# A change to a kernel

A Trainium2 kernel in raw Bass. Each change is traced through the code before it is run; then its result is given, and at the end why.

## The inputs

From the reference program:

~~~python
kernel_name = 'mk_xattn_ffn_d2_seqx_r8_758b27'
~~~

The reference program's inputs, by name, type and shape:

~~~text
x: float32 [32, 64, 512]
ctx_4096: float32 [32, 64, 512]
L0_ffn_lora_A: float32 [8, 16, 512]
L0_ffn_lora_B: float32 [8, 512, 16]
L0_ffn_W: float32 [512, 512]
L0_ffn_bias: float32 [512]
L0_ffn_lora_weights: float32 [8]
L1_xattn_Wq: float32 [512, 512]
L1_xattn_bq: float32 [512]
L1_xattn_Wk: float32 [512, 128]
L1_xattn_bk: float32 [128]
L1_xattn_Wv: float32 [512, 128]
L1_xattn_bv: float32 [128]
L1_xattn_Wo: float32 [512, 512]
L1_xattn_bo: float32 [512]
L1_ffn_gate_w: float32 [512, 8]
L1_ffn_up_w: float32 [512, 1024]
L1_ffn_down_w: float32 [1024, 512]
L1_ffn_fc1_w: float32 [512, 256]
L1_ffn_fc2_w: float32 [256, 512]
L1_ffn_expert_w: float32 [256, 256]
L1_ffn_ln_gamma: float32 [512]
L1_ffn_ln_beta: float32 [512]
~~~

## The kernel

This version passes the check below. Parts that the changes do not touch are left out, as marked.

~~~python
from contextlib import ExitStack
import concourse.bass as bass
import numpy as np
from concourse import mybir
ALU = mybir.AluOpType
ACT = mybir.ActivationFunctionType
AX = mybir.AxisListType
F32 = mybir.dt.float32
F32R = mybir.dt.float32r
BF16 = mybir.dt.bfloat16
P = 128
BATCHES, SEQ, D = 32, 64, 512
TOKENS = BATCHES * SEQ
NT = TOKENS // P
DC = D // P
TOP = 8
ADAPT, RANK = 8, 16
LORA_SCALE = 32 / RANK
NKV, GROUPS, HD = 8, 4, 16
KVW = NKV * HD
PAIRS = NKV // 2
INNER, LAT, EXPERTS = 1024, 256, 8
IC = INNER // P
EPS = 1e-5
REMOVED = -3.0e38
REMOVED_BELOW = -1.0e38
Q0, K0, V0, W0, DFT = 0, P, 3 * P, 7 * P, 9 * P
ICORR0, IOUT0, SEL0, FIRST = 0, 256, 384, 896
IDENT0, HEAD0, ONES0, HALF0, EPS0, SMALL = 896, 1024, 1032, 1064, 1065, 1066
def transform(n, inputs, swapped):
    h = n // 2
    m = np.zeros((inputs, n))
    s = np.arange(inputs)
    for f in range(h + 1):
        m[:, f] = np.cos(2 * np.pi * ((f * s) % n) / n)
    for f in range(1, h):
        m[:, h + f] = -np.sin(2 * np.pi * ((f * s) % n) / n)
    return np.roll(m, h, axis=1) if swapped else m
# ... lines 39 to 52 left out
def constants():
    dft = np.zeros((P, DFT))
    ends = lambda m: np.concatenate([m[:SEQ - 1], m[SEQ - 1:].sum(0, keepdims=True)])
    small = np.zeros((P, SMALL))
# ... lines 57 to 65 left out
        small[:, IOUT0 + SEQ * j:IOUT0 + SEQ * (j + 1)] = inverse(2 * SEQ, SEQ, j, -1)
    small[:, IDENT0:IDENT0 + P] = np.eye(P)
    small[:, HEAD0:HEAD0 + NKV] = np.repeat(np.eye(NKV), HD, axis=0)
    small[:, ONES0:ONES0 + 2 * HD] = np.kron(np.eye(2), np.ones((SEQ, HD)))
    for p in range(PAIRS):
        for h in range(2):
            small[2 * p + h, SEL0 + P * p + SEQ * h:SEL0 + P * p + SEQ * (h + 1)] = 1.0
    small[:, HALF0], small[:, EPS0] = -0.5, EPS
    return dft.astype(np.float32), small.astype(np.float32)
def wait(eng, sem, value):
    if not (isinstance(value, int) and value <= 0):
        eng.wait_ge(sem, value)
def build(nc, x, ctx_in, lora_a, lora_b, w0, b0, lora_w, wq, bq, wk, bk, wv, bv, wo, bo,
# ... lines 79 to 82 left out
    x2_rows = nc.dram_tensor("x2_rows", [TOKENS, D], F32, kind="Internal").ap()
    with ExitStack() as ctx:
        def sb(name, shape, dt=F32, stack=ctx):
            return stack.enter_context(nc.sbuf_tensor(name, shape, dt))
        def sem(name):
            return ctx.enter_context(nc.semaphore(name))
        bank = [ctx.enter_context(nc.psum_tensor(f"bank{i}", [P, 512], F32)) for i in range(6)]
        wide = ctx.enter_context(nc.psum_tensor("wide", [P, 1024], F32))
        bank += [wide[:, 0:512], wide[:, 512:1024]]
        small = sb("small", [P, SMALL - FIRST])
        selb = sb("selb", [NKV, PAIRS * P], BF16)
        ident = small[:, IDENT0 - FIRST:IDENT0 - FIRST + P]
        head_of = small[:, HEAD0 - FIRST:HEAD0 - FIRST + NKV]
        ones_bd = small[:, ONES0 - FIRST:ONES0 - FIRST + 2 * HD]
        half, eps = (small[:, c - FIRST:c - FIRST + 1] for c in (HALF0, EPS0))
        bq_all = sb("bq_all", [P, D])
        bkv_all = sb("bkv_all", [P, 2 * KVW])
        bo_all = sb("bo_all", [P, D])
        gamma_all = sb("gamma_all", [P, D])
        beta_all = sb("beta_all", [P, D])
# ... lines 103 to 123 left out
        xn1, qf, x2 = sb("xn1", [P, D]), sb("qf", [P, D]), sb("x2", [P, D])
# ... lines 125 to 133 left out
        first = one("first", [P, FIRST])
# ... lines 135 to 151 left out
        bn2, mv2, va2, rs2 = one("bn2", [P, 6]), one("mv2", [P, 2]), one("va2", [P, 1]), one("rs2", [P, 1])
        pass1.close()
        down_h, down_l = sb("down_h", [P, IC * D], F32R), sb("down_l", [P, IC * D], F32R)
        qt_h, qt_l = sb("qt_h", [P, D], F32R), sb("qt_l", [P, D], F32R)
        qt_b = sb("qt_b", [P, D], BF16)
        kt_h, kt_l = sb("kt_h", [P, P], F32R), sb("kt_l", [P, P], F32R)
        kbd_h, kbd_l = sb("kbd_h", [P, 2, D], F32R), sb("kbd_l", [P, 2, D], F32R)
        kbd_b = sb("kbd_b", [P, 2, D], BF16)
        gmax = sb("gmax", [P, GROUPS * NKV])
        ngm = sb("ngm", [NKV, GROUPS * P], BF16)
        probs = sb("probs", [P, 2, PAIRS, GROUPS * SEQ])
        vbd = sb("vbd", [P, 2, PAIRS, 2, HD])
        y = sb("y", [P, GROUPS, 2, SEQ])
        y_h, y_l = sb("y_h", [P, D], F32R), sb("y_l", [P, D], F32R)
        x2_res, x3, x3b, x3c, xn4 = (sb(n, [P, D]) for n in ("x2_res", "x3", "x3b", "x3c", "xn4"))
        t4_h, t4_l = sb("t4_h", [P, D], F32R), sb("t4_l", [P, D], F32R)
        logits, lg, rw = sb("logits", [P, EXPERTS]), sb("lg", [P, TOP]), sb("rw", [P, 1])
        stage2 = sb("stage2", [P, INNER + 2 * D])
        act2, routed, z = stage2[:, 0:INNER], stage2[:, INNER:INNER + D], stage2[:, INNER + D:]
        ht_h, ht_l = sb("ht_h", [P, D], F32R), sb("ht_l", [P, D], F32R)
        bn4, mv4, va4, rs4 = (sb(n, [P, w]) for n, w in (("bn4", 6), ("mv4", 2), ("va4", 1), ("rs4", 1)))
        bn5, mv5, va5, rs5 = (sb(n, [P, w]) for n, w in (("bn5", 6), ("mv5", 2), ("va5", 1), ("rs5", 1)))
        SEMS = """stage2_in stage2_hi stage2_lo vbd_zero
            tile_loaded ctx2_loaded res2_loaded out_stored
            bn3_s mv3_s va3_s rs3_s xn3_s bn4_s mv4_s va4_s rs4_s xn4_s bn5_s mv5_s va5_s rs5_s zn_s
            ct_ps ct_hi ct_lo kv_ps kv_s qx_ps qx_hi qx_lo qy_ps q_s
            qkt_ps kt_hi kt_lo qt_hi qt_lo qt_bs kbd_s vbd_s g_ps gmax_s gmt_ps ngm_s s_ps probs_s
            pv_ps den_s y_s y_hi y_lo wo_ps x2b_s x3_s x3b_s x3c_s
            t4_ps t4_hi t4_lo u_ps relu_s h_s gate_ps lg_s top_s rw_s rt_out_ps routed_s
            ht_ps ht_hi ht_lo dn_ps z_s zg_s o_s
            const_in dft_loaded first_in merge_in lora_in bcast_in stage_in dft_hi dft_lo sel_ready gate_split
            bt_ps coef_ready bt_ready ext_ps ext_ready ef_ps ef_ready w0_ps w0_hi w0_lo rt_ps rt_hi rt_lo
            fct_ps fct_ready stage_hi stage_lo
            x_loaded ctx_loaded res_loaded bn1_s mv1_s va1_s rs1_s xn1_s x_hi x_lo c_hi c_lo
            q_ps qf_s k_ps prod_s v_ps vf_s corr_ps tops_s rep_s shift_s exp_s mask_s sum_s inv_s wgt_s
            wt_ps wt_hi wt_lo wf_ps prod2_s o_ps x1_s bn2_s mv2_s va2_s rs2_s xn2_s x1b_s
            xt_ps xt_hi xt_lo ffn_ps x2_s x2_stored""".split()
        S = {name: sem(name) for name in SEMS}
        block = ctx.enter_context(nc.Block())
        def rows(dram, t):
            return dram[bass.ts(t, P), :]
        LEAD, PEELED = 3, 4
        def pass1_loop(eng, body, peeled=lambda i: None):
            for i in range(-LEAD, PEELED):
                body(i)
                peeled(i)
            with eng.Fori(PEELED, NT - LEAD - 1) as i:
                body(i)
            for i in range(NT - LEAD - 1, NT + 1):
                body(i)
                peeled(i)
        W_BANK, V_BANK = (3, 0), (1, 2, 3, 0)
        def live(t):
            return not isinstance(t, int) or 0 <= t < NT
        def min_tiles(n, t):
            return n * (min(t, NT) if isinstance(t, int) else t)
        LEAD2 = 4
        EARLY = NT - 2
        def early(i, later=0):
            return isinstance(i, int) and i == EARLY + later
        def turned_bank(t, bank_of_ctx):
            first_tile = isinstance(t, int) and t == 0
            return bank[(1 if first_tile else 7) if bank_of_ctx else (4 if first_tile else 5)]
        def down_staged(i):
            return isinstance(i, int) and i < 3 - LEAD2
        def pass2_loop(eng, body, peeled=lambda i: None):
            for i in range(1 - LEAD2, 2):
                body(i)
                peeled(i)
            with eng.Fori(2, NT - LEAD2) as i:
                body(i)
            for i in range(NT - LEAD2, NT + 1):
                body(i)
# ... lines 225 to 231 left out
        WEIGHTS = {
# ... lines 233 to 239 left out
        STAGED = {i: n + 1 for n, i in enumerate(WEIGHTS)}
        LANDED = {i: 16 * sum(len(w[0]) for k, w in WEIGHTS.items() if k <= i) for i in WEIGHTS}
        def staged_before(i):
            return isinstance(i, int) and i - 1 in WEIGHTS
        @block.sync
        def _(sp):
            sp.dma_start(small[:], small_in[:, FIRST:SMALL]).then_inc(S["const_in"], 16)
            sp.dma_start(x_in[:], rows(x_rows, 0)).then_inc(S["x_loaded"], 16)
            sp.dma_start(stage[0][:, 0:DFT], dft_in).then_inc(S["dft_loaded"], 16)
            sp.dma_start(ctx_t[:], rows(ctx_rows, 0)).then_inc(S["ctx_loaded"], 16)
            sp.dma_start(first[:], small_in[:, 0:FIRST]).then_inc(S["first_in"], 16)
            def load2(t):
                if live(t):
                    if isinstance(t, int) and t < 2:
                        sp.wait_ge(S["x2_stored"], 16 * (t + 1))
                        sp.wait_ge(S["xn1_s"], NT)
                        sp.wait_ge(S["c_lo"], NT)
                    wait(sp, S["qx_ps"], t)
                    sp.dma_start(xn3[:], rows(x2_rows, t)).then_inc(S["tile_loaded"], 16)
                    wait(sp, S["ct_ps"], t)
                    sp.dma_start(ctx2[:], rows(ctx_rows, t)).then_inc(S["ctx2_loaded"], 16)
            def body(i):
# ... lines 262 to 268 left out
                if live(t):
                    sp.wait_ge(S["x2_s"], t + 1)
                    sp.dma_start(rows(x2_rows, t), x2[:]).then_inc(S["x2_stored"], 16)
                if early(i, 1):
                    load2(1)
# ... lines 274 to 281 left out
            def peeled(i):
                if i == -3:
                    sp.dma_start(w0_raw[:], w0.rearrange("(c p) d -> p c d", p=P)).then_inc(S["lora_in"], 16)
                    sp.dma_start(a_raw[:], lora_a.rearrange("n r d -> (n r) d")).then_inc(S["lora_in"], 16)
                    for c in range(DC):
                        sp.dma_start(b_raw[:, c, :].rearrange("p (n r) -> p n r", n=ADAPT),
                                     lora_b[:, c * P:(c + 1) * P, :].rearrange("n o r -> o n r")
                                     ).then_inc(S["lora_in"], 16)
                    for n in range(ADAPT):
                        sp.dma_start(coef[n * RANK:(n + 1) * RANK, :],
                                     lora_w[n:n + 1].rearrange("(a b) -> a b", a=1).to_broadcast([RANK, 1])
                                     ).then_inc(S["lora_in"], 16)
                    sp.dma_start(b0_all[:], b0.rearrange("(a n) -> a n", a=1).to_broadcast([P, D])
                                 ).then_inc(S["bcast_in"], 16)
                if i == -2:
                    sp.dma_start(ex_raw[:], expert_w.rearrange("(c p) n -> p c n", p=P)).then_inc(S["merge_in"], 16)
                    sp.dma_start(fc2_raw[:], fc2_w.rearrange("(c p) n -> p c n", p=P)).then_inc(S["merge_in"], 16)
                    sp.dma_start(fc1_raw[:], fc1_w.rearrange("(c p) n -> p c n", p=P)).then_inc(S["merge_in"], 16)
                    sp.dma_start(gate_raw[:], gate_w.rearrange("(c p) n -> p c n", p=P)).then_inc(S["merge_in"], 16)
                    for tile, dram in ((bq_all[:], bq), (bkv_all[:, 0:KVW], bk), (bkv_all[:, KVW:2 * KVW], bv),
                                       (bo_all[:], bo), (gamma_all[:], gamma), (beta_all[:], beta)):
                        sp.dma_start(tile, dram.rearrange("(a n) -> a n", a=1).to_broadcast([P, tile.shape[1]])
                                     ).then_inc(S["bcast_in"], 16)
                if i in WEIGHTS:
                    sp.wait_ge(S["dft_lo"], 1)
                    wait(sp, S["stage_lo"], 2 * (STAGED[i] - 1))
                    for tile, dram in WEIGHTS[i][0]:
                        sp.dma_start(tile, dram).then_inc(S["stage_in"], 16)
            pass1_loop(sp, body, peeled)
            def body2(i):
                if not isinstance(i, int) or i + 4 >= 2:
                    load2(i + 4)
                t = i + 2
                if live(t):
                    wait(sp, S["x3_s"], t)
                    sp.dma_start(x2_res[:], rows(x2_rows, t)).then_inc(S["res2_loaded"], 16)
                t = i - 1
                if live(t):
                    sp.wait_ge(S["o_s"], t + 1)
                    sp.dma_start(rows(out_rows, t), z[:]).then_inc(S["out_stored"], 16)
            def peeled2(i):
                if i == 1 - LEAD2:
                    sp.wait_ge(S["x2_stored"], 16 * NT)
                    sp.wait_ge(S["stage_lo"], 2 * len(WEIGHTS))
                if down_staged(i):
                    c = i + LEAD2 - 1
                    wait(sp, S["stage2_lo"], c)
                    sp.dma_start(stage2[:].rearrange("p (c n) -> p c n", c=DC), down_v[:, DC * c:DC * (c + 1), :]
                                 ).then_inc(S["stage2_in"], 16)
            pass2_loop(sp, body2, peeled2)
            sp.wait_ge(S["out_stored"], 16 * NT)
        @block.scalar
        def _(act):
            act.wait_ge(S["dft_loaded"], 16)
            act.activation(dft_h[:], stage[0][:, 0:DFT], ACT.Copy).then_inc(S["dft_hi"], 1)
            act.wait_ge(S["first_in"], 16)
            act.activation(selb[:], first[0:NKV, SEL0:SEL0 + PAIRS * P], ACT.Copy).then_inc(S["sel_ready"], 1)
            def context_high(t):
                if live(t):
                    act.wait_ge(S["ct_ps"], t + 1)
                    wait(act, S["kv_ps"], t)
                    act.activation(ct_h[:], turned_bank(t, True)[:], ACT.Copy).then_inc(S["ct_hi"], 1)
            def query_high(t):
                if live(t):
                    act.wait_ge(S["qx_ps"], t + 1)
                    wait(act, S["qy_ps"], t)
                    act.activation(xt_h[:], turned_bank(t, False)[:], ACT.Copy).then_inc(S["qx_hi"], 1)
            def value_spectrum(t, parts):
                for n in parts:
                    act.wait_ge(S["v_ps"], 4 * t + n + 1)
                    act.activation(vf[:, n // 2, n % 2, :], bank[V_BANK[n]][:], ACT.Copy).then_inc(S["vf_s"], 1)
            def body(i):
                t = i + 2
                if live(t):
                    act.wait_ge(S["q_ps"], t + 1)
                    wait(act, S["prod_s"], 2 * t)
                    act.activation(qf[:], bank[0][:], ACT.Copy).then_inc(S["qf_s"], 1)
                if staged_before(i):
                    act.wait_ge(S["stage_in"], LANDED[i - 1])
                    if i > 1:
                        act.wait_ge(S["rt_lo"], DC)
                    target = WEIGHTS[i - 1][1]
                    act.activation(target, stage[0][:, 0:target.shape[1]], ACT.Copy).then_inc(S["stage_hi"], 1)
                t = i
                if live(t):
                    act.wait_ge(S["xt_ps"], t + 1)
                    wait(act, S["ffn_ps"], t)
                    act.activation(x1t_h[:], bank[5][:], ACT.Copy).then_inc(S["xt_hi"], 1)
                if early(i):
                    context_high(0)
# ... lines 372 to 392 left out
                if live(t):
                    act.wait_ge(S["wt_ps"], t + 1)
                    wait(act, S["wf_ps"], 2 * t)
                    act.activation(wt_h[:], bank[5][:], ACT.Copy).then_inc(S["wt_hi"], 1)
            def peeled(i):
                if i == -2:
# ... lines 399 to 402 left out
                if i == -1:
                    act.wait_ge(S["merge_in"], 64)
                    act.activation(gate_hl[:, :, 0, :], gate_raw[:], ACT.Copy).then_inc(S["gate_split"], 1)
                    act.wait_ge(S["ext_ps"], 1)
                    act.activation(ex_t[:].rearrange("p a b -> p (a b)"), bank[7][:], ACT.Copy).then_inc(S["ext_ready"], 1)
                    for c in range(2):
                        act.wait_ge(S["ef_ps"], c + 1)
                        act.activation(ex_fc2[:, c, :], bank[6 + c][:], ACT.Copy).then_inc(S["ef_ready"], 1)
                    for c in range(2):
                        act.wait_ge(S["fct_ps"], c + 1)
                        act.activation(fc1_t[:, c, :], bank[6 + c][:], ACT.Copy).then_inc(S["fct_ready"], 1)
                    for c in range(DC):
                        act.wait_ge(S["rt_ps"], c + 1)
                        act.activation(rt_h[:, c * D:(c + 1) * D], bank[6 + c % 2][:], ACT.Copy
                                       ).then_inc(S["rt_hi"], 1)
            pass1_loop(act, body, peeled)
            act.wait_ge(S["x2_s"], NT)
            def body2(i):
                t = i + 1
                if live(t):
                    act.wait_ge(S["t4_ps"], t + 1)
                    wait(act, S["rt_out_ps"], t)
                    act.activation(t4_h[:], bank[4][:], ACT.Copy).then_inc(S["t4_hi"], 1)
                t = i + 3
                if live(t):
                    act.wait_ge(S["qkt_ps"], t + 1)
                    wait(act, S["kbd_s"], 6 * t)
                    act.activation(kt_h[:], bank[1][:, 0:P], ACT.Copy).then_inc(S["kt_hi"], 1)
                    wait(act, S["s_ps"], 2 * t)
                    act.activation(qt_h[:], bank[0][:], ACT.Copy).then_inc(S["qt_hi"], 1)
                    wait(act, S["g_ps"], 4 * t)
                    act.activation(qt_b[:], bank[0][:], ACT.Copy).then_inc(S["qt_bs"], 1)
                t = i
                if live(t):
                    act.wait_ge(S["ht_ps"], 2 * t + 1)
                    wait(act, S["dn_ps"], 2 * t)
                    act.activation(ht_h[:], bank[5][:], ACT.Copy).then_inc(S["ht_hi"], 1)
                    wait(act, S["o_s"], t)
                    act.wait_ge(S["x3b_s"], t + 1)
                    act.activation(x3c[:], x3b[:], ACT.Copy).then_inc(S["x3c_s"], 1)
                context_high(i + 4)
                if down_staged(i):
                    c = i + LEAD2 - 1
                    act.wait_ge(S["stage2_in"], 16 * (c + 1))
                    act.activation(down_h[:, DC * D * c:DC * D * (c + 1)], stage2[:], ACT.Copy).then_inc(S["stage2_hi"], 1)
                t = i + 2
                if live(t):
                    act.wait_ge(S["y_s"], 2 * t + 2)
                    wait(act, S["wo_ps"], t)
                    act.activation(y_h[:], y[:].rearrange("p g b q -> p (g b q)"), ACT.Copy).then_inc(S["y_hi"], 1)
                t = i + 1
                if live(t):
                    if isinstance(t, int) and t == 0:
                        act.wait_ge(S["stage2_lo"], 2)
                    wait(act, S["ht_ps"], 2 * t)
                    for c in range(2):
# ... lines 459 to 461 left out
                if live(t):
                    act.wait_ge(S["ht_ps"], 2 * t + 2)
                    act.wait_ge(S["dn_ps"], 2 * t + 1)
                    act.activation(ht_h[:], bank[5][:], ACT.Copy).then_inc(S["ht_hi"], 1)
                query_high(i + 4)
                t = i + 3
                if live(t):
                    act.wait_ge(S["gmt_ps"], t + 1)
                    wait(act, S["s_ps"], 2 * t)
                    act.activation(ngm[:], bank[1][0:NKV, :], ACT.Copy, scale=-1.0).then_inc(S["ngm_s"], 1)
                    act.wait_ge(S["s_ps"], 2 * t + 1)
                    wait(act, S["pv_ps"], 2 * t)
                    act.activation(probs[:, 0].rearrange("p a b -> p (a b)"), wide[:], ACT.Exp, scale=HD ** -0.5
                                   ).then_inc(S["probs_s"], 1)
                t = i + 1
                if live(t):
                    act.wait_ge(S["rt_out_ps"], t + 1)
                    act.wait_ge(S["rw_s"], t + 1)
                    wait(act, S["z_s"], t)
                    act.activation(routed[:], bank[4][:], ACT.Copy, scale=rw[:]).then_inc(S["routed_s"], 1)
                t = i + 3
                if live(t):
                    act.wait_ge(S["s_ps"], 2 * t + 2)
                    act.activation(probs[:, 1].rearrange("p a b -> p (a b)"), wide[:], ACT.Exp, scale=HD ** -0.5
                                   ).then_inc(S["probs_s"], 1)
            pass2_loop(act, body2)
        @block.gpsimd
        def _(pool):
            def rstd(t, mv, var, rs, n):
                pool.wait_ge(S[f"mv{n}_s"], t + 1)
                pool.tensor_tensor(var[:], mv[:, 1:2], eps, ALU.add).then_inc(S[f"va{n}_s"], 1)
                pool.wait_ge(S[f"va{n}_s"], t + 1)
                pool.tensor_tensor(rs[:], var[:], half, ALU.pow).then_inc(S[f"rs{n}_s"], 1)
            pool.wait_ge(S["const_in"], 16)
            def body(i):
                t = i + 3
# ... lines 498 to 520 left out
            def low_half(i, part):
                hi, lo = WEIGHTS[i][1:]
                n = lo.shape[1] // 2
                k = slice(n * part, n * (part + 1))
                pool.wait_ge(S["stage_hi"], STAGED[i])
                pool.tensor_tensor(lo[:, k], stage[0][:, k], hi[:, k].bitcast(F32), ALU.subtract
                                   ).then_inc(S["stage_lo"], 1)
            pass1_loop(pool, body)
            pool.wait_ge(S["x2_s"], NT)
            heads = head_of.unsqueeze(2).to_broadcast([P, NKV, SEQ])
            def body2(i):
                t = i - 1
                if live(t):
                    pool.wait_ge(S["zn_s"], t + 1)
                    pool.tensor_tensor(z[:], z[:], gamma_all[:], ALU.mult).then_inc(S["zg_s"], 1)
                    pool.wait_ge(S["zg_s"], t + 1)
                    pool.wait_ge(S["x3c_s"], t + 1)
                    pool.tensor_tensor(z[:], z[:], x3c[:], ALU.add).then_inc(S["o_s"], 1)
                t = i + 3
                if live(t):
                    def spread(out, kt, b):
                        k = kt[:, SEQ * b:SEQ * (b + 1)].bitcast(F32).unsqueeze(1).to_broadcast([P, NKV, SEQ])
                        pool.tensor_tensor(out[:, b, :].rearrange("p (h k) -> p h k", h=NKV), k, heads, ALU.mult
                                           ).then_inc(S["kbd_s"], 1)
                    pool.wait_ge(S["kt_hi"], t + 1)
                    wait(pool, S["g_ps"], 4 * t)
                    spread(kbd_b, kt_h, 0)
                    spread(kbd_b, kt_h, 1)
                t = i + 4
                if live(t):
                    rstd(t, mv3, va3, rs3, 3)
                t = i + 2
                if live(t):
                    pool.wait_ge(S["y_hi"], t + 1)
                    wait(pool, S["wo_ps"], t)
                    pool.tensor_tensor(y_l[:], y[:].rearrange("p g b q -> p (g b q)"), y_h[:].bitcast(F32),
                                       ALU.subtract).then_inc(S["y_lo"], 1)
                    pool.wait_ge(S["res2_loaded"], 16 * (t + 1))
                    pool.tensor_tensor(x2_res[:], x2_res[:], bo_all[:], ALU.add).then_inc(S["x2b_s"], 1)
                t = i + 1
                if live(t):
                    pool.wait_ge(S["x3_s"], t + 1)
                    wait(pool, S["x3c_s"], t)
                    pool.tensor_tensor(x3b[:], x3[:], beta_all[:], ALU.add).then_inc(S["x3b_s"], 1)
                t = i + 3
                if live(t):
                    wait(pool, S["s_ps"], 2 * t)
                    spread(kbd_h, kt_h, 0)
                    spread(kbd_h, kt_h, 1)
                    pool.wait_ge(S["kt_lo"], t + 1)
                    spread(kbd_l, kt_l, 0)
                    spread(kbd_l, kt_l, 1)
                t = i + 2
                if live(t):
                    rstd(t, mv4, va4, rs4, 4)
                t = i + 1
                if live(t):
                    pool.wait_ge(S["relu_s"], 2 * t + 2)
                    pool.tensor_tensor(act2[:], act2[:], act2[:], ALU.mult).then_inc(S["h_s"], 1)
                t = i
                if live(t):
                    rstd(t, mv5, va5, rs5, 5)
            pass2_loop(pool, body2)
        def wait_alone(eng, sem, value, done, times):
            value = value if isinstance(value, int) else eng.snap(eng.to_reg(value))
            eng.wait_ge(done, times)
            wait(eng, sem, value)
        @block.vector
        def _(dve):
            def context_low(t):
                if live(t):
                    dve.wait_ge(S["ct_hi"], t + 1)
                    wait(dve, S["kv_ps"], t)
                    dve.tensor_tensor(ct_l[:], turned_bank(t, True)[:], ct_h[:].bitcast(F32), ALU.subtract
                                      ).then_inc(S["ct_lo"], 1)
                    dve.wait_ge(S["tile_loaded"], 16 * (t + 1))
                    dve.bn_stats(bn3[:], xn3[:]).then_inc(S["bn3_s"], 1)
                    wait_alone(dve, S["bn3_s"], t + 1, S["x_loaded"], 16)
                    dve.bn_aggr(mv3[:], bn3[:]).then_inc(S["mv3_s"], 1)
            def normalised(t):
                if live(t):
                    dve.wait_ge(S["rs3_s"], t + 1)
                    dve.tensor_scalar(xn3[:], xn3[:], mv3[:, 0:1], rs3[:], ALU.subtract, ALU.mult
                                      ).then_inc(S["xn3_s"], 1)
            def keys_values(t):
                if live(t):
                    dve.wait_ge(S["kv_ps"], t + 1)
                    wait(dve, S["qkt_ps"], t)
                    wait(dve, S["vbd_s"], t)
                    dve.tensor_tensor(kv_sb[:], bank[2][:, 0:2 * KVW], bkv_all[:], ALU.add).then_inc(S["kv_s"], 1)
                    dve.wait_ge(S["qx_hi"], t + 1)
                    wait(dve, S["qy_ps"], t)
                    dve.tensor_tensor(xt_l[:], turned_bank(t, False)[:], xt_h[:].bitcast(F32), ALU.subtract
                                      ).then_inc(S["qx_lo"], 1)
            def queries(t):
                if live(t):
                    dve.wait_ge(S["qy_ps"], t + 1)
                    wait(dve, S["qkt_ps"], t)
                    dve.tensor_tensor(q_sb[:].rearrange("p (g h d) -> p h g d", g=GROUPS, h=NKV),
                                      bank[0][:].rearrange("p (h g d) -> p h g d", g=GROUPS, h=NKV),
                                      bq_all[:].rearrange("p (h g d) -> p h g d", g=GROUPS, h=NKV), ALU.add
                                      ).then_inc(S["q_s"], 1)
# ... lines 623 to 725 left out
            def peeled(i):
# ... lines 727 to 739 left out
                if i == -1:
                    dve.wait_ge(S["gate_split"], 1)
                    dve.tensor_tensor(gate_hl[:, :, 1, :], gate_raw[:], gate_hl[:, :, 0, :].bitcast(F32), ALU.subtract
                                      ).then_inc(S["gate_split"], 1)
                    for c in range(DC):
                        dve.wait_ge(S["rt_hi"], c + 1)
# ... lines 746 to 748 left out
            pass1_loop(dve, body, peeled)
            dve.wait_ge(S["x2_s"], NT)
            dve.memset(vbd[:], 0.0).then_inc(S["vbd_zero"], 1)
            dve.wait_ge(S["vbd_zero"], 1)
            def maxima(t, groups):
                for g in groups:
                    dve.wait_ge(S["g_ps"], 4 * t + g + 1)
                    dve.tensor_reduce(gmax[:, NKV * g:NKV * (g + 1)],
                                      bank[g % 2][:].rearrange("p (h k) -> p h k", h=NKV), AX.X, ALU.max
                                      ).then_inc(S["gmax_s"], 1)
            def body2(i):
                t = i + 1
                if live(t):
                    dve.wait_ge(S["t4_hi"], t + 1)
                    wait(dve, S["rt_out_ps"], t)
                    dve.tensor_tensor(t4_l[:], bank[4][:], t4_h[:].bitcast(F32), ALU.subtract).then_inc(S["t4_lo"], 1)
                t = i + 3
                if live(t):
                    dve.wait_ge(S["kt_hi"], t + 1)
                    wait(dve, S["kbd_s"], 6 * t)
                    dve.tensor_tensor(kt_l[:], bank[1][:, 0:P], kt_h[:].bitcast(F32), ALU.subtract).then_inc(S["kt_lo"], 1)
                    dve.wait_ge(S["qt_bs"], t + 1)
                    wait(dve, S["s_ps"], 2 * t)
                    dve.tensor_tensor(qt_l[:], bank[0][:], qt_h[:].bitcast(F32), ALU.subtract).then_inc(S["qt_lo"], 1)
                t = i
                if live(t):
                    dve.wait_ge(S["ht_hi"], 2 * t + 1)
                    wait(dve, S["dn_ps"], 2 * t)
                    dve.tensor_tensor(ht_l[:], bank[5][:], ht_h[:].bitcast(F32), ALU.subtract).then_inc(S["ht_lo"], 1)
                context_low(i + 4)
                t = i + 2
                if live(t):
                    wait(dve, S["y_lo"], t)
                    for b in range(2):
                        part = bank[2 + b][:].rearrange("p (n g q) -> p n g q", n=2, g=GROUPS)
                        dve.wait_ge(S["pv_ps"], 2 * t + b + 1)
                        dve.reciprocal(y[:, :, b, :], part[:, 1]).then_inc(S["den_s"], 1)
                        dve.wait_ge(S["den_s"], 2 * t + b + 1)
                        dve.tensor_tensor(y[:, :, b, :], part[:, 0], y[:, :, b, :], ALU.mult).then_inc(S["y_s"], 1)
                normalised(i + 4)
                t = i + 1
# ... lines 790 to 799 left out
                if live(t):
                    wait(dve, S["gmt_ps"], t)
                    maxima(t, (0, 1))
                t = i + 2
                if live(t):
                    dve.wait_ge(S["wo_ps"], t + 1)
                    dve.wait_ge(S["x2b_s"], t + 1)
                    wait(dve, S["x3b_s"], t)
                    dve.tensor_tensor(x3[:], bank[2][:], x2_res[:], ALU.add).then_inc(S["x3_s"], 1)
                    dve.wait_ge(S["x3_s"], t + 1)
                    dve.bn_stats(bn4[:], x3[:]).then_inc(S["bn4_s"], 1)
# ... lines 811 to 859 left out
        def _(pe):
            def split_product(out_ps, w_hi, w_lo, m_hi, m_lo, start, stop):
                pe.matmul(out_ps, w_hi, m_hi, start=start, stop=False)
                pe.matmul(out_ps, w_hi, m_lo, start=False, stop=False)
                return pe.matmul(out_ps, w_lo, m_hi, start=False, stop=stop)
# ... lines 865 to 867 left out
            def cols(w, c, n):
                return w[:, c * n:(c + 1) * n]
            def turn_context(t):
                if live(t):
                    pe.wait_ge(S["ctx2_loaded"], 16 * (t + 1))
                    wait(pe, S["probs_s"], 2 * (t - 1))
                    if isinstance(t, int) and t == 0:
                        pe.wait_ge(S["vf_s"], 4 * NT)
                        pe.wait_ge(S["rep_s"], NT)
                    for c in range(DC):
                        last = pe.transpose(cols(turned_bank(t, True), c, P), cols(ctx2, c, P), ident)
                    last.then_inc(S["ct_ps"], 1)
# ... lines 880 to 892 left out
            def queries(t):
                if live(t):
                    pe.wait_ge(S["qx_lo"], t + 1)
                    wait(pe, S["gmax_s"], 4 * t)
                    for c in range(DC):
                        last = split_product(bank[0][:], cols(xt_h, c, P), cols(xt_l, c, P),
                                             cols(wq_h, c, D), cols(wq_l, c, D), c == 0, c == DC - 1)
                    last.then_inc(S["qy_ps"], 1)
            def transform(out_ps, col, hi, lo):
                w = slice(col, col + P)
                return split_product(out_ps[:], dft_h[:, w], dft_l[:, w], hi[:], lo[:], True, True)
# ... lines 904 to 1023 left out
            def capped(n, t):
                return n * (min(max(t, 0), NT) if isinstance(t, int) else t)
            def body2(i):
# ... lines 1027 to 1063 left out
                if live(t):
                    pe.wait_ge(S["t4_lo"], t + 1)
                    wait(pe, S["probs_s"], capped(2, t + 2))
                    for n in range(2):
                        if n == 1:
# ... lines 1069 to 1081 left out
                def rough_scores(t, g):
                    for b in range(2):
                        last = pe.matmul(bank[g % 2][SEQ * b:SEQ * (b + 1), :],
                                         qt_b[:, P * g + SEQ * b:P * g + SEQ * (b + 1)], kbd_b[:, b, :],
                                         start=True, stop=True)
                    last.then_inc(S["g_ps"], 1)
                def down(t, part):
                    for c in range(DC):
                        last = split_product(bank[3][:], cols(ht_h, c, P), cols(ht_l, c, P),
                                             cols(down_h, DC * part + c, D), cols(down_l, DC * part + c, D),
                                             part == 0 and c == 0, part == 1 and c == DC - 1)
                    last.then_inc(S["dn_ps"], 1)
                t = i + 3
                if live(t):
                    pe.wait_ge(S["kbd_s"], 6 * t + 2)
                    pe.wait_ge(S["qt_bs"], t + 1)
                    pe.wait_ge(S["qt_lo"], t + 1)
                    pe.wait_ge(S["kt_lo"], t + 1)
                    for g in (0, 1):
                        rough_scores(t, g)
                t = i
# ... lines 1103 to 1109 left out
                if live(t):
                    pe.wait_ge(S["y_lo"], t + 1)
                    for g in range(GROUPS):
                        last = split_product(bank[2][:], cols(y_h, g, P), cols(y_l, g, P),
                                             cols(wo_h, g, D), cols(wo_l, g, D), g == 0, g == GROUPS - 1)
                    last.then_inc(S["wo_ps"], 1)
                t = i
                if live(t):
# ... lines 1118 to 1121 left out
                if live(t):
                    for g in (2, 3):
                        pe.wait_ge(S["gmax_s"], 4 * t + g - 1)
                        rough_scores(t, g)
                t = i + 1
# ... lines 1127 to 1134 left out
                if live(t):
                    pe.wait_ge(S["gmax_s"], 4 * t + 4)
                    for g in range(GROUPS):
                        last = pe.transpose(bank[1][0:NKV, P * g:P * (g + 1)], cols(gmax, g, NKV), ident)
                    last.then_inc(S["gmt_ps"], 1)
                t = i
                if live(t):
                    pe.wait_ge(S["ht_lo"], 2 * t + 2)
                    down(t, 1)
                def scores(t, b):
                    for p in range(PAIRS):
                        ps = wide[:, 256 * p:256 * (p + 1)]
                        k = slice(P * p, P * (p + 1))
                        by_group = lambda a: a[:].rearrange("r (g b q) -> r g b q", g=GROUPS, b=2)[:, :, b, :]
                        split_product(ps, kbd_h[:, b, k], kbd_l[:, b, k], by_group(qt_h), by_group(qt_l), True, False)
                        last = pe.matmul(ps, selb[:, k], by_group(ngm), start=False, stop=True)
                    last.then_inc(S["s_ps"], 1)
                t = i + 3
                if live(t):
                    pe.wait_ge(S["kbd_s"], 6 * t + 6)
                    pe.wait_ge(S["qt_lo"], t + 1)
                    pe.wait_ge(S["ngm_s"], t + 1)
                    wait(pe, S["relu_s"], 2 * (t - 1))
                    scores(t, 0)
                queries(i + 4)
                t = i + 3
                if live(t):
                    pe.wait_ge(S["probs_s"], 2 * t + 1)
                    scores(t, 1)
            pass2_loop(pe, body2)
_INS = ["x", "ctx_4096", "L0_ffn_lora_A", "L0_ffn_lora_B", "L0_ffn_W", "L0_ffn_bias", "L0_ffn_lora_weights",
# ... lines 1166 to 1168 left out
def kernel(**inputs):
# ... lines 1170 to 1175 left out
    dft, small = constants()
    named = [(name, _np.ascontiguousarray(inputs[name])) for name in _INS] + [("dft", dft), ("small", small)]
    for name, a in named:
        arrays[f"in_{name}"] = a
        args.append(nc.dram_tensor(f"in_{name}", a.shape, _mybir.dt.from_np(a.dtype), kind="ExternalInput").ap())
    out = nc.dram_tensor("out", (BATCHES, SEQ, D), _mybir.dt.float32, kind="ExternalOutput").ap()
# ... lines 1182 to 1184 left out
~~~

## The check

Each version is built for the chip and then run in the instruction-level simulator with its race detector on. The run must end, and the outputs must be finite and agree with the reference within bounds. A version can fail by a data race, a semaphore race, a deadlock, NaN or inf, wrong values, a read of memory that it has not written, or a refusal by the build. The simulator fills memory that was never written with NaN and refuses most reads of bytes that still belong to an earlier tile.

## Change 1, to the kernel above

~~~diff
--- before.py
+++ after.py
@@ -25,8 +25,11 @@
 REMOVED = -3.0e38
 REMOVED_BELOW = -1.0e38
 Q0, K0, V0, W0, DFT = 0, P, 3 * P, 7 * P, 9 * P
-ICORR0, IOUT0, SEL0, FIRST = 0, 256, 384, 896
-IDENT0, HEAD0, ONES0, HALF0, EPS0, SMALL = 896, 1024, 1032, 1064, 1065, 1066
+ICORR0, IOUT0, FIRST = 0, 256, 384
+IDENT0, HEAD0, PAIR0, ONES0, HALF0, EPS0, SEL0 = 384, 512, 520, 522, 554, 555, 556
+SMALL = SEL0 + PAIRS * P
+STACK = 2 * HD
+GUARD = 3 * STACK
 def transform(n, inputs, swapped):
     h = n // 2
     m = np.zeros((inputs, n))
@@ -69,7 +72,8 @@
     small[:, ONES0:ONES0 + 2 * HD] = np.kron(np.eye(2), np.ones((SEQ, HD)))
     for p in range(PAIRS):
         for h in range(2):
-            small[2 * p + h, SEL0 + P * p + SEQ * h:SEL0 + P * p + SEQ * (h + 1)] = 1.0
+            small[GUARD + 2 * p + h, SEL0 + P * p + SEQ * h:SEL0 + P * p + SEQ * (h + 1)] = 1.0
+    small[:, PAIR0:PAIR0 + 2] = np.tile(np.repeat(np.eye(2), HD, axis=0), (PAIRS, 1))
     small[:, HALF0], small[:, EPS0] = -0.5, EPS
     return dft.astype(np.float32), small.astype(np.float32)
 def wait(eng, sem, value):
@@ -89,10 +93,10 @@
         bank = [ctx.enter_context(nc.psum_tensor(f"bank{i}", [P, 512], F32)) for i in range(6)]
         wide = ctx.enter_context(nc.psum_tensor("wide", [P, 1024], F32))
         bank += [wide[:, 0:512], wide[:, 512:1024]]
-        small = sb("small", [P, SMALL - FIRST])
-        selb = sb("selb", [NKV, PAIRS * P], BF16)
+        small = sb("small", [P, SEL0 - FIRST])
         ident = small[:, IDENT0 - FIRST:IDENT0 - FIRST + P]
         head_of = small[:, HEAD0 - FIRST:HEAD0 - FIRST + NKV]
+        head_of_pair = small[:, PAIR0 - FIRST:PAIR0 - FIRST + 2]
         ones_bd = small[:, ONES0 - FIRST:ONES0 - FIRST + 2 * HD]
         half, eps = (small[:, c - FIRST:c - FIRST + 1] for c in (HALF0, EPS0))
         bq_all = sb("bq_all", [P, D])
@@ -155,14 +159,18 @@
         qt_h, qt_l = sb("qt_h", [P, D], F32R), sb("qt_l", [P, D], F32R)
         qt_b = sb("qt_b", [P, D], BF16)
         kt_h, kt_l = sb("kt_h", [P, P], F32R), sb("kt_l", [P, P], F32R)
-        kbd_h, kbd_l = sb("kbd_h", [P, 2, D], F32R), sb("kbd_l", [P, 2, D], F32R)
+        k_pairs = x2[0:GUARD].rearrange("r (p n) -> r p n", p=PAIRS)
+        k_stack = sb("k_stack", [P, PAIRS, 2, P], F32R)
+        q_stack = sb("q_stack", [P, PAIRS, D], F32R)
         kbd_b = sb("kbd_b", [P, 2, D], BF16)
         gmax = sb("gmax", [P, GROUPS * NKV])
-        ngm = sb("ngm", [NKV, GROUPS * P], BF16)
         probs = sb("probs", [P, 2, PAIRS, GROUPS * SEQ])
         vbd = sb("vbd", [P, 2, PAIRS, 2, HD])
-        y = sb("y", [P, GROUPS, 2, SEQ])
-        y_h, y_l = sb("y_h", [P, D], F32R), sb("y_l", [P, D], F32R)
+        with ExitStack() as tmp:
+            y = sb("y", [P, GROUPS, 2, SEQ], stack=tmp)
+        y_l = sb("y_l", [P, D], F32R)
+        y_flat = y[:].rearrange("p g b q -> p (g b q)")
+        y_h = sb("y_h", [P, D], F32R)
         x2_res, x3, x3b, x3c, xn4 = (sb(n, [P, D]) for n in ("x2_res", "x3", "x3b", "x3c", "xn4"))
         t4_h, t4_l = sb("t4_h", [P, D], F32R), sb("t4_l", [P, D], F32R)
         logits, lg, rw = sb("logits", [P, EXPERTS]), sb("lg", [P, TOP]), sb("rw", [P, 1])
@@ -175,11 +183,11 @@
             tile_loaded ctx2_loaded res2_loaded out_stored
             bn3_s mv3_s va3_s rs3_s xn3_s bn4_s mv4_s va4_s rs4_s xn4_s bn5_s mv5_s va5_s rs5_s zn_s
             ct_ps ct_hi ct_lo kv_ps kv_s qx_ps qx_hi qx_lo qy_ps q_s
-            qkt_ps kt_hi kt_lo qt_hi qt_lo qt_bs kbd_s vbd_s g_ps gmax_s gmt_ps ngm_s s_ps probs_s
+            sel_in sel_s qs_s kp_s qkt_ps kt_hi kt_lo qt_hi qt_lo qt_bs kbd_s vbd_s g_ps gmax_s gmt_ps ngm_s s_ps probs_s
             pv_ps den_s y_s y_hi y_lo wo_ps x2b_s x3_s x3b_s x3c_s
             t4_ps t4_hi t4_lo u_ps relu_s h_s gate_ps lg_s top_s rw_s rt_out_ps routed_s
             ht_ps ht_hi ht_lo dn_ps z_s zg_s o_s
-            const_in dft_loaded first_in merge_in lora_in bcast_in stage_in dft_hi dft_lo sel_ready gate_split
+            const_in dft_loaded first_in merge_in lora_in bcast_in stage_in dft_hi dft_lo  gate_split
             bt_ps coef_ready bt_ready ext_ps ext_ready ef_ps ef_ready w0_ps w0_hi w0_lo rt_ps rt_hi rt_lo
             fct_ps fct_ready stage_hi stage_lo
             x_loaded ctx_loaded res_loaded bn1_s mv1_s va1_s rs1_s xn1_s x_hi x_lo c_hi c_lo
@@ -243,7 +251,7 @@
             return isinstance(i, int) and i - 1 in WEIGHTS
         @block.sync
         def _(sp):
-            sp.dma_start(small[:], small_in[:, FIRST:SMALL]).then_inc(S["const_in"], 16)
+            sp.dma_start(small[:], small_in[:, FIRST:SEL0]).then_inc(S["const_in"], 16)
             sp.dma_start(x_in[:], rows(x_rows, 0)).then_inc(S["x_loaded"], 16)
             sp.dma_start(stage[0][:, 0:DFT], dft_in).then_inc(S["dft_loaded"], 16)
             sp.dma_start(ctx_t[:], rows(ctx_rows, 0)).then_inc(S["ctx_loaded"], 16)
@@ -314,6 +322,8 @@
                 t = i + 2
                 if live(t):
                     wait(sp, S["x3_s"], t)
+                    if isinstance(t, int) and t == 0:
+                        sp.wait_ge(S["sel_s"], 1)
                     sp.dma_start(x2_res[:], rows(x2_rows, t)).then_inc(S["res2_loaded"], 16)
                 t = i - 1
                 if live(t):
@@ -323,6 +333,7 @@
                 if i == 1 - LEAD2:
                     sp.wait_ge(S["x2_stored"], 16 * NT)
                     sp.wait_ge(S["stage_lo"], 2 * len(WEIGHTS))
+                    sp.dma_start(x2_res[GUARD:, :], small_in[GUARD:, SEL0:SMALL]).then_inc(S["sel_in"], 16)
                 if down_staged(i):
                     c = i + LEAD2 - 1
                     wait(sp, S["stage2_lo"], c)
@@ -334,8 +345,12 @@
         def _(act):
             act.wait_ge(S["dft_loaded"], 16)
             act.activation(dft_h[:], stage[0][:, 0:DFT], ACT.Copy).then_inc(S["dft_hi"], 1)
-            act.wait_ge(S["first_in"], 16)
-            act.activation(selb[:], first[0:NKV, SEL0:SEL0 + PAIRS * P], ACT.Copy).then_inc(S["sel_ready"], 1)
+            def stack(out, halves, parts):
+                for part in parts:
+                    for p in range(PAIRS):
+                        last = act.activation(out[STACK * part:STACK * (part + 1), p, :],
+                                              halves[STACK * p:STACK * (p + 1), :].bitcast(F32), ACT.Copy)
+                return last
             def context_high(t):
                 if live(t):
                     act.wait_ge(S["ct_ps"], t + 1)
@@ -426,9 +441,9 @@
                 t = i + 3
                 if live(t):
                     act.wait_ge(S["qkt_ps"], t + 1)
-                    wait(act, S["kbd_s"], 6 * t)
+                    wait(act, S["kbd_s"], 3 * t)
                     act.activation(kt_h[:], bank[1][:, 0:P], ACT.Copy).then_inc(S["kt_hi"], 1)
-                    wait(act, S["s_ps"], 2 * t)
+                    wait(act, S["qt_lo"], t)
                     act.activation(qt_h[:], bank[0][:], ACT.Copy).then_inc(S["qt_hi"], 1)
                     wait(act, S["g_ps"], 4 * t)
                     act.activation(qt_b[:], bank[0][:], ACT.Copy).then_inc(S["qt_bs"], 1)
@@ -445,11 +460,32 @@
                     c = i + LEAD2 - 1
                     act.wait_ge(S["stage2_in"], 16 * (c + 1))
                     act.activation(down_h[:, DC * D * c:DC * D * (c + 1)], stage2[:], ACT.Copy).then_inc(S["stage2_hi"], 1)
+                t = i + 3
+                if live(t):
+                    if isinstance(t, int) and t == 0:
+                        act.wait_ge(S["x2_stored"], 16 * NT)
+                        act.wait_ge(S["sel_in"], 16)
+                        for p in range(PAIRS):
+                            act.activation(q_stack[GUARD:, p, :], x2_res[GUARD:, :], ACT.Copy, scale=0.0)
+                        for b in range(2):
+                            sel = act.activation(k_stack[GUARD:, :, b, :], x2_res[GUARD:, :].rearrange("r (p n) -> r p n", p=PAIRS), ACT.Copy)
+                        sel.then_inc(S["sel_s"], 1)
+                    wait(act, S["kbd_s"], 3 * t)
+                    stack(k_pairs, kt_h, (0, 2))
+                    act.wait_ge(S["kt_lo"], t + 1)
+                    stack(k_pairs, kt_l, (1,)).then_inc(S["kp_s"], 1)
+                    wait(act, S["s_ps"], 2 * t)
+                    stack(q_stack, qt_h, (0,))
                 t = i + 2
                 if live(t):
                     act.wait_ge(S["y_s"], 2 * t + 2)
                     wait(act, S["wo_ps"], t)
-                    act.activation(y_h[:], y[:].rearrange("p g b q -> p (g b q)"), ACT.Copy).then_inc(S["y_hi"], 1)
+                    act.activation(y_h[:], y_flat, ACT.Copy).then_inc(S["y_hi"], 1)
+                t = i + 3
+                if live(t):
+                    stack(q_stack, qt_h, (1,))
+                    act.wait_ge(S["qt_lo"], t + 1)
+                    stack(q_stack, qt_l, (2,)).then_inc(S["qs_s"], 1)
                 t = i + 1
                 if live(t):
                     if isinstance(t, int) and t == 0:
@@ -468,7 +504,10 @@
                 if live(t):
                     act.wait_ge(S["gmt_ps"], t + 1)
                     wait(act, S["s_ps"], 2 * t)
-                    act.activation(ngm[:], bank[1][0:NKV, :], ACT.Copy, scale=-1.0).then_inc(S["ngm_s"], 1)
+                    for p in range(PAIRS):
+                        last = act.activation(q_stack[GUARD:GUARD + NKV, p, :], bank[1][0:NKV, :],
+                                              ACT.Copy, scale=-1.0)
+                    last.then_inc(S["ngm_s"], 1)
                     act.wait_ge(S["s_ps"], 2 * t + 1)
                     wait(act, S["pv_ps"], 2 * t)
                     act.activation(probs[:, 0].rearrange("p a b -> p (a b)"), wide[:], ACT.Exp, scale=HD ** -0.5
@@ -553,7 +592,7 @@
                 if live(t):
                     pool.wait_ge(S["y_hi"], t + 1)
                     wait(pool, S["wo_ps"], t)
-                    pool.tensor_tensor(y_l[:], y[:].rearrange("p g b q -> p (g b q)"), y_h[:].bitcast(F32),
+                    pool.tensor_tensor(y_l[:], y_flat, y_h[:].bitcast(F32),
                                        ALU.subtract).then_inc(S["y_lo"], 1)
                     pool.wait_ge(S["res2_loaded"], 16 * (t + 1))
                     pool.tensor_tensor(x2_res[:], x2_res[:], bo_all[:], ALU.add).then_inc(S["x2b_s"], 1)
@@ -564,12 +603,13 @@
                     pool.tensor_tensor(x3b[:], x3[:], beta_all[:], ALU.add).then_inc(S["x3b_s"], 1)
                 t = i + 3
                 if live(t):
+                    pool.wait_ge(S["kp_s"], t + 1)
                     wait(pool, S["s_ps"], 2 * t)
-                    spread(kbd_h, kt_h, 0)
-                    spread(kbd_h, kt_h, 1)
-                    pool.wait_ge(S["kt_lo"], t + 1)
-                    spread(kbd_l, kt_l, 0)
-                    spread(kbd_l, kt_l, 1)
+                    pool.tensor_tensor(k_stack[0:GUARD].rearrange("r p b (h k) -> r (p b) h k", h=2),
+                                       k_pairs.rearrange("r p (b k) -> r (p b) k", b=2).unsqueeze(2)
+                                       .to_broadcast([GUARD, 2 * PAIRS, 2, SEQ]),
+                                       head_of_pair[0:GUARD].unsqueeze(1).unsqueeze(3)
+                                       .to_broadcast([GUARD, 2 * PAIRS, 2, SEQ]), ALU.mult).then_inc(S["kbd_s"], 1)
                 t = i + 2
                 if live(t):
                     rstd(t, mv4, va4, rs4, 4)
@@ -765,10 +805,10 @@
                 t = i + 3
                 if live(t):
                     dve.wait_ge(S["kt_hi"], t + 1)
-                    wait(dve, S["kbd_s"], 6 * t)
+                    wait(dve, S["kbd_s"], 3 * t)
                     dve.tensor_tensor(kt_l[:], bank[1][:, 0:P], kt_h[:].bitcast(F32), ALU.subtract).then_inc(S["kt_lo"], 1)
                     dve.wait_ge(S["qt_bs"], t + 1)
-                    wait(dve, S["s_ps"], 2 * t)
+                    wait(dve, S["qs_s"], t)
                     dve.tensor_tensor(qt_l[:], bank[0][:], qt_h[:].bitcast(F32), ALU.subtract).then_inc(S["qt_lo"], 1)
                 t = i
                 if live(t):
@@ -778,7 +818,7 @@
                 context_low(i + 4)
                 t = i + 2
                 if live(t):
-                    wait(dve, S["y_lo"], t)
+                    wait(dve, S["wo_ps"], t)
                     for b in range(2):
                         part = bank[2 + b][:].rearrange("p (n g q) -> p n g q", n=2, g=GROUPS)
                         dve.wait_ge(S["pv_ps"], 2 * t + b + 1)
@@ -1093,7 +1133,7 @@
                     last.then_inc(S["dn_ps"], 1)
                 t = i + 3
                 if live(t):
-                    pe.wait_ge(S["kbd_s"], 6 * t + 2)
+                    pe.wait_ge(S["kbd_s"], 3 * t + 2)
                     pe.wait_ge(S["qt_bs"], t + 1)
                     pe.wait_ge(S["qt_lo"], t + 1)
                     pe.wait_ge(S["kt_lo"], t + 1)
@@ -1143,16 +1183,15 @@
                     down(t, 1)
                 def scores(t, b):
                     for p in range(PAIRS):
-                        ps = wide[:, 256 * p:256 * (p + 1)]
-                        k = slice(P * p, P * (p + 1))
-                        by_group = lambda a: a[:].rearrange("r (g b q) -> r g b q", g=GROUPS, b=2)[:, :, b, :]
-                        split_product(ps, kbd_h[:, b, k], kbd_l[:, b, k], by_group(qt_h), by_group(qt_l), True, False)
-                        last = pe.matmul(ps, selb[:, k], by_group(ngm), start=False, stop=True)
+                        last = pe.matmul(wide[:, 256 * p:256 * (p + 1)], k_stack[:, p, b, :],
+                                         q_stack[:, p, :].rearrange("r (g b q) -> r g b q", g=GROUPS, b=2)[:, :, b, :],
+                                         start=True, stop=True)
                     last.then_inc(S["s_ps"], 1)
                 t = i + 3
                 if live(t):
-                    pe.wait_ge(S["kbd_s"], 6 * t + 6)
-                    pe.wait_ge(S["qt_lo"], t + 1)
+                    pe.wait_ge(S["kbd_s"], 3 * t + 3)
+                    pe.wait_ge(S["sel_s"], 1)
+                    pe.wait_ge(S["qs_s"], t + 1)
                     pe.wait_ge(S["ngm_s"], t + 1)
                     wait(pe, S["relu_s"], 2 * (t - 1))
                     scores(t, 0)
~~~

### Trace

1. Hunks in order.
- Constants: `FIRST` 896→384, new `PAIR0`, `SEL0=556`, `SMALL=1068`, `STACK=32`, `GUARD=96`. The selector moves to rows 96..103.
- SBUF: `selb`, `kbd_h/l` and `ngm` go. `k_pairs` (a view of `x2`), `k_stack`, `q_stack` and `head_of_pair` come. `y` is released before `y_l` is allocated.
- Semaphores: `sel_in sel_s qs_s kp_s` in, `sel_ready` out.
- SP: selector DMA into `x2_res[96:]`; `sel_s` wait before the first `x2_res` load.
- ACT: `stack`, tile-0 fill, four `-gmax` copies. `kbd_s` counts go 6→3 per tile, and the `qt_h` guard becomes `qt_lo`.
- Pool: one product into `k_stack`. DVE: guards become `qs_s` and `wo_ps`. PE: one matmul per pair and half.

2. Shapes of the score. `stack` puts `halves[32p:32p+32]` into rows 32·part of slot p. Keys hold parts (hi, lo, hi) and queries hold (hi, hi, lo), giving kh·qh + kl·qh + kh·ql, as `split_product` gave. `head_of_pair` row r is one at column (r mod 32)//16, so the Pool product is block diagonal per head: output [96,8,2,64], inputs broadcast to the same. Three free dims already occur in `queries`. The selector sets row 96+2p+h, columns 64h..64h+63 of pair p, against `q_stack` row 96+j holding -gmax of head j. Rows 104..127 are zero on both sides. Values agree.

3. Are all 128 rows of both stacks written before `scores`? Rows 0..95 come under `kbd_s >= 3t+3` and `qs_s >= t+1`, and rows 96..127 under `sel_s >= 1` and `ngm_s`. The zero fill multiplies loaded selector data by 0.0, which is finite. Closed by those four PE waits.

4. Is `x2` free when `k_pairs` is written? Tile 0 does `act.wait_ge(S["x2_stored"], 16 * NT)`, so the last store has read it. `x2` comes from the outer stack. Lines 125 to 133, where another alias could exist, are left out. On the printed lines this holds.

5. `x2_res` lies in memory allocated after `pass1.close()`, and the selector DMA is issued at i=-3. SP first waits `x2_stored` 16·NT, which implies `x2_s` NT, the point at which ACT, Pool and DVE also enter pass 2. The tile-0 row load at i=-2 waits `sel_s`, posted by ACT after its selector reads. Closed.

6. Space per partition: added 4096 (`k_stack`) + 8192 (`q_stack`) + 8 (`small`). Removed 8192 (`kbd`) + 1024 (`selb`) + 1024 (`ngm`) + 2048 (`y` sharing with `y_l`). Net is 8 bytes more. Semaphores rise by three and stay near 153, under the 256 on the core, of which some are reserved. `first` shrinks. Whether an omitted line still names `sel_ready` cannot be seen.

7. `y` and `y_l` share bytes if the released slot is reused. ACT reads `y` for `y_h`, and Pool waits `y_hi` before writing `y_l` elementwise over `y`. PE reads `y_l`, and DVE waits `wo_ps` ≥ t before the next `y`. Shared or not, this is ordered.

8. Counts. Tile 0 raises `kbd_s` to 2 by the `kbd_b` spreads and to 3 by the stack product. Rough scores wait 2 and scores wait 3; tile 1 waits 5 and 6. The guards `3 * t` mean that tile t-1 is complete. `k_pairs` rewrite waits `kbd_s` 3t, `k_stack` rewrite waits `s_ps` 2t, `kt_l` rewrite waits `kbd_s` 3t (which implies `kp_s` t), and `qt_l` rewrite waits `qs_s` t. All hold.

9. Deadlock? ACT needs `kt_lo` t+1, which DVE posts from `kt_hi` before waiting on `qt_bs`, and ACT has already posted `qt_bs`. Pool reaches `kp_s` only after `y_hi` of tile i+2, while ACT posts `kp_s` before `y_hi`. `s_ps` 2t belongs to the previous PE trip. No cycle on the printed lines.

10. ACT reading its own results. `act.activation(kt_h[:], ...)` posts `kt_hi`, and later the same engine runs `stack(k_pairs, kt_h, (0, 2))`. What orders the read after the write? Before it stands `wait(act, S["kbd_s"], 3 * t)`, which speaks of tile t-1; `kt_lo >= t+1` comes only after these reads. ACT never waits on `kt_hi`. Formerly only Pool and DVE read `kt_h`, each with a `kt_hi` wait.

11. Could another wait carry the order? `context_high(i + 4)` waits `ct_ps`. If PE turns that context after rough scores, which wait on `kbd_s` 3t+2, then `kt_hi` is implied; the position of that call is left out. At the last tile it cannot help: t=NT-1 has i=NT-4, and `context_high(NT)` is not live. The remaining waits there, `ht_ps`, `dn_ps`, `x3b_s` and `o_s`, concern tile i or older, and no printed line of theirs involves `kt_hi` of NT-1. On printed lines the read is unordered.

12. `qt_h` repeats this. `stack(q_stack, qt_h, (0,))` follows `kt_lo >= t+1`, posted before DVE waits `qt_bs`, so `qt_hi` is not implied. The first wait that implies it, `qt_lo >= t+1`, comes after parts 0 and 1 have been read. Likewise, tile 0's zero fill of `q_stack[GUARD:]` and the -gmax write to rows 96..103 are two ACT writes. `gmt_ps` descends from `gmax_s`, not from `sel_s`.

13. Is queue order enough? The Trainium skill (PSUM page) calls the ScalarE queue strict FIFO, which orders issue. Its VectorE page measures same-engine read-after-write as stale without a semaphore, including a ScalarE accumulator output used as the next op's `scale`, and says that one intervening DVE op removed the staleness. Here several ACT operations intervene, but that measurement is for DVE. The kernel waits on its own completions elsewhere: `den_s`, `x3_s` and `bn3_s` on DVE, `zg_s` and `va` on Pool, even `vbd_zero` between two DVE writes. The ACT reads lack this.

14. Weighing. Arithmetic, aliasing, counts and space hold. The remaining fault is ACT reading `kt_h` and `qt_h` with no completion wait, firmest at tile NT-1, plus the unordered double write of `q_stack`. The forecast is a data race. The doubt is whether the detector accepts in-order ACT instructions with others between them.

Verdict before the run: it fails with a data race (chance of passing: 45 in 100).

### Result

The version failed with a data race.

~~~text
RaceCondition: Single-core race (core 0)
READ(kt_h) without proper synchronization with prior op WRITE(kt_h) which is Activation instruction #183, but this READ is only synchronized with Activation instructions through #182.
Prior Instruction I-609 : ACT Activation wait:S[qkt_ps]>=1 out=[dt.float32r@kt_h_set:[[128, 128], [1, 128]]] in=[dt.float32@bank1_set:[[512, 128], [1, 128]], 0, 1, 0] func=ActivationFunctionType.Copy  update:S[kt_hi]++1
Current Instruction I-625 : ACT Activation out=[dt.float32@x2_set:[[512, 32], [1, 128]]] in=[dt.float32@kt_h_set:[[128, 32], [1, 128]], 0, 1, 0] func=ActivationFunctionType.Copy 
~~~

## Trying a fix

Step 10 found this: I-609 (#183) writes `kt_h` and posts `kt_hi`; I-625 reads it for `k_pairs`, synchronized only through #182. Step 12 names the same slip at `qt_h` and at the two writes of `q_stack` rows 96..103. The fix gives all three waits on ACT's own completions.

~~~diff
--- before.py
+++ after.py
@@ -472,8 +472,10 @@
                         sel.then_inc(S["sel_s"], 1)
                     wait(act, S["kbd_s"], 3 * t)
+                    act.wait_ge(S["kt_hi"], t + 1)
                     stack(k_pairs, kt_h, (0, 2))
                     act.wait_ge(S["kt_lo"], t + 1)
                     stack(k_pairs, kt_l, (1,)).then_inc(S["kp_s"], 1)
                     wait(act, S["s_ps"], 2 * t)
+                    act.wait_ge(S["qt_hi"], t + 1)
                     stack(q_stack, qt_h, (0,))
                 t = i + 2
@@ -505,4 +507,5 @@
                     act.wait_ge(S["gmt_ps"], t + 1)
                     wait(act, S["s_ps"], 2 * t)
+                    act.wait_ge(S["sel_s"], 1)
                     for p in range(PAIRS):
                         last = act.activation(q_stack[GUARD:GUARD + NKV, p, :], bank[1][0:NKV, :],
~~~

Each added wait names an increment that ACT issued earlier, so none can deadlock, and no count or space total changes. `kt_hi` and `qt_hi` reach t+1 before the reads, and `sel_s` follows the zero fill in ACT order. The `qt_h` rewrite is already ordered by `s_ps`, which descends from `qs_s`. The risk left is a second fault hidden later in pass 2, such as the released `y` or a left-out user of `x2`; passing is the likelier outcome. Chance of passing: 77 in 100.

The patched version passed the check.

The run confirms that the reported race on `kt_h` is gone and that no second fault shows in the simulator; the patched version was not run on a chip. The three waits went in together, so the run does not prove the need for the `qt_hi` and `sel_s` waits. Whether the `sel_s` wait was needed rests on left-out lines: ACT posts `qx_hi` for tile 1 between the zero fill and the -gmax copies, and where DVE waits for it, before or after the last maxima of tile 0, is not printed. The patch cures the fault and keeps the whole change. The `sel_s` wait matters at tile 0 alone and could stand under a test for it.

## Why change 1 failed

The deciding rule, from the message, is that program order on ACT does not count as completion: a read back needs a wait that covers the write, or an explicit drain. Before change 1 the printed readers of `kt_h` were on Pool and DVE, each behind `kt_hi`. Chip harm is unclear: the Trainium skill's VectorE page measures stale reads in the very next instruction, and here several ACT instructions stand between the write and the read.

The trace in hindsight. The forecast before the first run was right. Step 10 decided it. Step 12 is partly false: it calls `qt_lo` "The first wait that implies it" after "parts 0 and 1 have been read". From i=-2 on, `act.wait_ge(S["y_s"], 2 * t + 2)` stands before part 1, and DVE posts that `y_s` only after its `qt_bs` wait for tile i+3; no printed line covers part 0, and at tile 0 neither part is covered. Step 11 rested partly on the left-out position of the context turn, and step 14 took tile NT-1 as firmest; the race was reported at tile 0. Step 11's list of remaining waits leaves out `qt_lo` and `g_ps`, which speak of tile t-1 and do not cover the write either. Step 14's doubt is settled: the detector does not accept ACT program order alone for this read after write. The double write of `q_stack`, which step 12 calls a fault, was not reported; in the patched version `sel_s` orders it.

To carry over. When a change makes an engine read back a buffer that it writes itself and that formerly only other engines read, look, before the first read, for an explicit drain or for a wait that covers that write: one on its own semaphore, or one on a semaphore that another engine posts only after it has waited for that write. A wait that follows the read does not serve, nor does one on another engine's semaphore, whatever tile it speaks of, if that engine posts it before it has waited for that write.
